# A change to a kernel

A Trainium2 kernel in raw Bass. Each change is traced through the code before it is run; then its result is given, and at the end why.

## The inputs

From the reference program:

~~~python
kernel_name = 'mk_sandwich_d2_jaxref_r8_b8f403'
~~~

The reference program's inputs, by name, type and shape:

~~~text
L0_attn_x: float32 [4, 1024, 128]
L0_attn_W_in: float32 [512, 128]
L0_attn_conv_w: float32 [256, 1, 3]
L0_attn_conv_b: float32 [256]
L0_attn_W_xproj: float32 [40, 256]
L0_attn_W_dt: float32 [256, 8]
L0_attn_b_dt: float32 [256]
L0_attn_A_log: float32 [256, 16]
L0_attn_D: float32 [256]
L0_attn_W_out: float32 [128, 256]
L0_ffn_gate_w: float32 [8, 128]
L0_ffn_W1: float32 [8, 128, 512]
L0_ffn_b1: float32 [8, 512]
L0_ffn_W2: float32 [8, 512, 128]
L0_ffn_b2: float32 [8, 128]
L0_ffn_sW1: float32 [128, 512]
L0_ffn_sb1: float32 [512]
L0_ffn_sW2: float32 [512, 128]
L0_ffn_sb2: float32 [128]
L1_attn_Wq: float32 [128, 512]
L1_attn_Wkv: float32 [128, 1024]
L1_attn_Wout: float32 [512, 128]
L1_attn_lambda_q1: float32 [32]
L1_attn_lambda_k1: float32 [32]
L1_attn_lambda_q2: float32 [32]
L1_attn_lambda_k2: float32 [32]
L1_attn_gamma: float32 [64]
L1_ffn_ln1_w: float32 [128]
L1_ffn_ln1_b: float32 [128]
L1_ffn_ln2_w: float32 [128]
L1_ffn_ln2_b: float32 [128]
L1_ffn_smha_sim: float32 [128, 8]
L1_ffn_smha_gates: float32 [8]
L1_ffn_q_proj: float32 [8, 128, 128]
L1_ffn_k_proj: float32 [8, 128, 128]
L1_ffn_v_proj: float32 [8, 128, 128]
L1_ffn_o_proj: float32 [8, 128, 128]
L1_ffn_moe_sim: float32 [128, 8]
L1_ffn_moe_gates: float32 [8]
L1_ffn_w1: float32 [8, 128, 128]
L1_ffn_w2: float32 [8, 128, 128]
~~~

## The kernel

This version passes the check below. Parts that the changes do not touch are left out, as marked.

~~~python
import math
from contextlib import ExitStack
import numpy as np
import concourse.bass as bass
from concourse import mybir
F32 = mybir.dt.float32
F16 = mybir.dt.float16
BF16 = mybir.dt.bfloat16
U32 = mybir.dt.uint32
ALU = mybir.AluOpType
ACT = mybir.ActivationFunctionType
AX = mybir.AxisListType.X
NB, T, C = 4, 1024, 128
NT = T // 128
LAMBDA_INIT = 0.8 - 0.6 * math.exp(-0.3)
PARAMS = {
    "x": (NB * T, C), "winT": (128, 512), "convw": (128, 2, 3), "convb": (128, 2),
    "wx": (128, 2, 104), "wdt": (8, 256), "bdt": (128, 2), "alog": (128, 2, 16), "dcol": (128, 2),
    "woT": (128, 2, 128),
    "gwT": (128, 8), "w1": (128, 9, 512), "b1": (128, 9, 4), "w2": (128, 9, 4, 128), "b2": (9, 128),
    "wqk": (128, 1024), "wv": (128, 512), "wout": (128, 4, 128), "lam": (4, 32), "gam": (128, 1),
    "lnp": (4, 128), "sims": (128, 2, 8), "gates": (2, 8),
# ... lines 23 to 25 left out
class Step:
    def __init__(self, queue, emit, after, sem=None):
        self.queue, self.emit, self.after, self.sem = queue, emit, after, sem
        self.awaited, self.count = False, 0
class Slot:
    def __init__(self, ap):
        self.ap, self.free = ap, []
class Ring:
    def __init__(self, aps):
        self.slots, self.n = [Slot(a) for a in aps], 0
    def take(self):
        s = self.slots[self.n % len(self.slots)]
        self.n += 1
        return s
def flat(xs):
    out = []
    for x in xs:
        if isinstance(x, (list, tuple)):
            out += flat(x)
        elif x is not None:
            out.append(x)
    return out
def program(nc, d, out, phases="MFAD"):
    ctx = ExitStack()
    with ctx:
        def sb(name, shape, dt=F32):
            return ctx.enter_context(nc.sbuf_tensor(name, shape, dt))[tuple(slice(None) for _ in shape)]
        def sem(name):
            return ctx.enter_context(nc.semaphore(name))
        ps = [ctx.enter_context(nc.psum_tensor(f"ps{i}", [128, 1024], F32)) for i in range(4)]
        bank = [Slot(ps[i // 2][:, 512 * (i % 2):512 * (i % 2) + 512]) for i in range(8)]
        queues = {q: [] for q in ("pe", "act", "dve", "pool", "sp")}
        own = {q: sem("s_" + q) for q in queues}
        def add(q, emit, *after, sem=None):
            s = Step(q, emit, flat(after), sem)
            for a in s.after:
                a.awaited = True
            queues[q].append(s)
            return s
        def mm(o, l, r, st, sp, *after):
            return add("pe", lambda e: e.matmul(o, l, r, start=st, stop=sp), *after)
        def tr(o, i, idn, *after):
            return add("pe", lambda e: e.transpose(o, i, idn), *after)
        def act(o, i, f, *after, bias=0.0, scale=1.0, acc=None):
            if f == ACT.Copy:
                return add("act", lambda e: e.activation(o, i, f, scale=scale), *after)
            return add("act", lambda e: e.activation(o, i, f, bias=bias, scale=scale, accum_out=acc), *after)
        def tt(o, a, b, op, *after, q="dve"):
            return add(q, lambda e: e.tensor_tensor(o, a, b, op), *after)
        def ts(o, a, s1, s2, op0, op1, *after, q="dve"):
            if op1 is None:
                return add(q, lambda e: e.tensor_scalar(o, a, s1, None, op0), *after)
            return add(q, lambda e: e.tensor_scalar(o, a, s1, s2, op0, op1), *after)
        def stt(o, a, s, b, op0, op1, *after):
            return add("dve", lambda e: e.scalar_tensor_tensor(out=o, in0=a, scalar=s, in1=b, op0=op0, op1=op1),
                       *after)
        def cp(o, a, *after, q="dve"):
            return add(q, lambda e: e.tensor_copy(o, a), *after)
        def red(o, a, op, *after, negate=False):
            return add("dve", lambda e: e.tensor_reduce(o, a, AX, op, negate=negate), *after)
        def recip(o, a, *after):
            return add("dve", lambda e: e.reciprocal(o, a), *after)
        def dma(o, i, s, *after, q="sp"):
            return add(q, lambda e: e.dma_start(o, i), *after, sem=s)
        def fill(o, v, *after, q="dve"):
            return add(q, lambda e: e.memset(o, v), *after)
        X = sb("X", [128, 32, 128])
        ident = sb("ident", [128, 128])
        iota8 = sb("iota8", [128, 8])
        tri = sb("tri", [128, 128])
        SEL = sb("sel", [128, 4096], BF16)
        sel = SEL[0:96, :].rearrange("p (n c) -> p n c", n=32)
        half = sb("half", [128, 3, 64])
        lnp = sb("lnp", [128, 4, 128])
        small = {}
        for k in ("convw", "convb", "wx", "bdt", "alog", "dcol", "gwT", "b1", "gam", "sims", "woT"):
            small[k] = sb(k, list(PARAMS[k]))
        wdt = sb("wdt", [104, 256])
        b2 = sb("b2", [9, 128])
# ... lines 105 to 107 left out
        BIG = sb("BIG", [128, 9216])
        WB = sb("WB", [128, 9216])
        s_x = [sem(f"s_x{b}") for b in range(NB)]
        s_c = sem("s_c")
        consts = []
        def load(dst, name, view=None):
            consts.append(dma(dst, d[name] if view is None else view, s_c))
        xin = d["x"].rearrange("(n p) c -> p n c", p=128)
        xload = [dma(X[:, 0:8, :], xin[:, 0:8, :], s_x[0])]
        load(ident[:, :], "ident")
        load(winT[:, :], "winT")
        for k in ("convw", "convb", "wx", "bdt", "alog", "dcol", "gwT", "b1", "gam", "sims", "woT"):
            ap = small[k]
            load(ap[tuple(slice(None) for _ in PARAMS[k])], k)
        load(wdt[96:104, :], "wdt")
        load(iota8[:, :], "iota8")
# ... lines 124 to 130 left out
        K = consts[-1]
        for b in range(1, NB):
            xload.append(dma(X[:, 8 * b:8 * b + 8, :], xin[:, 8 * b:8 * b + 8, :], s_x[b]))
        H0 = fill(half[:, 0, :], -0.5, q="pool")
        H1 = fill(half[:, 1, :], 0.5, q="pool")
        xtok = {b: [xload[b]] for b in range(NB)}
        st_ring = Ring([sb(f"st{i}", [128, 8, 10]) for i in range(4)])
        def layernorm(src, deps, dst, dst_free):
            n = len(src)
            s = st_ring.take()
            st, fr = s.ap, s.free
            a = [add("dve", (lambda j: lambda e: e.bn_stats(st[:, j, 0:6], src[j]))(j), deps[j], fr)
                 for j in range(n)]
            g = [add("dve", (lambda j: lambda e: e.bn_aggr(st[:, j, 6:8], st[:, j, 0:6]))(j), a[j])
                 for j in range(n)]
            e1 = ts(st[:, 0:n, 8:9], st[:, 0:n, 7:8], 1e-5, None, ALU.add, None, g[-1], q="pool")
            e2 = tt(st[:, 0:n, 9:10], st[:, 0:n, 8:9], half[:, 0, 0:n].rearrange("p (n o) -> p n o", o=1),
                    ALU.pow, e1, H0, q="pool")
            yield 3
            o = [ts(dst[j], src[j], st[:, j, 6:7], st[:, j, 9:10], ALU.subtract, ALU.mult, e2, dst_free)
                 for j in range(n)]
            s.free = [o[-1]]
            return o
        big = Ring([BIG[:, 1024 * i:1024 * i + 1024] for i in range(9)])
        ln_buf = Ring([sb(f"lnb{i}", [128, 8, 128]) for i in range(2)])
        xT_ring = Ring([sb(f"xT{i}", [128, 1024]) for i in range(2)])
        def transposes(src, deps, dstslot, banks, ev="act"):
            fr = dstslot.free
            toks = []
            n = len(src)
            for h in range((n + 3) // 4):
                bk = banks[h % len(banks)]
                m = min(4, n - 4 * h)
                t = [tr(bk.ap[:, 128 * j:128 * j + 128], src[4 * h + j], ident[:, :], deps[4 * h + j], K,
                        bk.free) for j in range(m)]
                o, i = dstslot.ap[:, 512 * h:512 * h + 128 * m], bk.ap[:, 0:128 * m]
                if ev == "act":
                    c = act(o, i, ACT.Copy, t[-1], fr)
                else:
                    c = cp(o, i, t[-1], fr)
                bk.free = [c]
                toks.append(c)
            return toks, t[-1]
        def tiles_of(b):
            return [X[:, 8 * b + j, :] for j in range(8)]
        def residual(src, deps, b, src_slots, q="dve"):
            s = ln_buf.take()
            o = yield from layernorm(src, deps, [s.ap[:, j, :] for j in range(8)], s.free)
            for sl in src_slots:
                sl.free = [o[-1]]
            r = tt(X[:, 8 * b:8 * b + 8, :], X[:, 8 * b:8 * b + 8, :], s.ap[:, :, :], ALU.add, o[-1], xtok[b], q=q)
            s.free = [r]
            xtok[b] = [r]
            return r
        MA = sb("MA", [128, 5 * 2048 + 2052])
        zs, uc, dl, du, yy = [MA[:, 2048 * i:2048 * i + 2048].rearrange("p (c t) -> p c t", c=2) for i in range(5)]
        up = MA[:, 10240:12292].rearrange("p (c t) -> p c t", c=2)
        aneg = sb("aneg", [128, 32])
        BC = sb("bc", [128, 3072], BF16)
        bc = BC[0:96, :].rearrange("p (k t) -> p k t", k=3)
        mfree = {k: [] for k in ("up", "zs", "uc", "dl", "du", "yy", "bc")}
        pad = [fill(up[:, c, k:k + 1], 0.0, q="pool") for c in range(2) for k in (0, 1025)][-1]
        a1 = act(aneg[:, :], small["alog"][:, :, :].rearrange("p c n -> p (c n)"), ACT.Exp, K)
        A_OK = ts(aneg[:, :], aneg[:, :], -1.0, None, ALU.mult, None, a1)
        S_OK = []
        for k in range(3):
            o, i = sel[32 * k:32 * k + 32, :, :], ident[32 * k:32 * k + 32, 32 * k:32 * k + 32].rearrange(
                "p (n o) -> p n o", o=1).to_broadcast([32, 32, 128])
            S_OK.append(cp(o, i, K) if k == 2 else act(o, i, ACT.Copy, K))
        done = set()
        def mamba(b):
            B = bank[0:4]
            s = ln_buf.take()
            o = yield from layernorm(tiles_of(b), [xtok[b]] * 8, [s.ap[:, j, :] for j in range(8)], s.free)
            yield 5
            xs = xT_ring.take()
            xt, last = transposes([s.ap[:, j, :] for j in range(8)], o, xs, B[0:2])
            s.free = [last]
            yield 2
            zt, ut = [], []
            k = 0
            for c in (2, 3, 0, 1):
                for h in range(2):
                    bk = B[k % 4]
                    k += 1
                    m = mm(bk.ap, winT[:, 128 * c:128 * c + 128], xs.ap[:, 512 * h:512 * h + 512], True, True,
                           xt[h], bk.free, K)
                    if c < 2:
                        t = act(up[:, c, 1 + 512 * h:513 + 512 * h], bk.ap, ACT.Copy, m, mfree["up"])
                        ut.append(t)
                    else:
                        t = act(zs[:, c - 2, 512 * h:512 * h + 512], bk.ap, ACT.Silu, m, mfree["zs"])
                        zt.append(t)
                    bk.free = [t]
                    yield 0.9
                xs.free = [m]
            cw, cb = small["convw"], small["convb"]
            cv = [big.take() for _ in range(2)]
            u = []
            for c in range(2):
                t = ts(cv[c].ap, up[:, c, 0:1024], cw[:, c, 0:1], cb[:, c:c + 1], ALU.mult, ALU.add,
                       ut[2 * c + 1], pad, cv[c].free)
                yield 1.2
                t = stt(cv[c].ap, up[:, c, 1:1025], cw[:, c, 1:2], cv[c].ap, ALU.mult, ALU.add, t)
                yield 1.2
                t = stt(cv[c].ap, up[:, c, 2:1026], cw[:, c, 2:3], cv[c].ap, ALU.mult, ALU.add, t)
                yield 1.2
                u.append(act(uc[:, c, :], cv[c].ap, ACT.Silu, t, mfree["uc"]))
                cv[c].free = [u[c]]
            mfree["up"] = [t]
            yield 1
            p0 = ps[0]
            for h in range(2):
                for c in range(2):
                    m = mm(p0[0:104, 512 * h:512 * h + 512], small["wx"][:, c, :], uc[:, c, 512 * h:512 * h + 512],
                           c == 0, c == 1, u[c], B[0].free, B[1].free)
                    yield 0.9
            r1 = big.take()
            rr = r1.ap[0:96, :]
            hi = cp(bc[:, 1, :], p0[0:96, :], m, mfree["bc"])
            dtb = big.take()
            dt = act(dtb.ap[96:104, :], p0[96:104, :], ACT.Copy, m, dtb.free)
            x1 = tt(rr, p0[0:96, :], bc[:, 1, :], ALU.subtract, hi, r1.free)
            B[0].free = B[1].free = [x1, dt]
            yield 2.2
            mid = cp(bc[:, 2, :], rr, x1)
            lo = tt(bc[:, 0, :], rr, bc[:, 2, :], ALU.subtract, mid)
            r1.free = [lo]
            yield 2
            f1 = cp(bc[32:64, 0, :], bc[32:64, 2, :], lo)
            bcok = [cp(bc[0:32, 0, :], bc[0:32, 1, :], f1)]
            dts = []
            vs, es = [], []
            for c in range(2):
# ... lines 265 to 271 left out
                t1 = act(v.ap, pp[:, :], ACT.Identity, m, v.free, bias=bd)
                t2 = act(e.ap, pp[:, :], ACT.Abs, m, e.free, bias=bd)
                bb[0].free = bb[1].free = [t2]
                vs.append((v, t1))
                es.append((e, t2))
                yield 2
            dtb.free = [m]
            yield 2
            es = [(e, act(e.ap, e.ap, ACT.Exp, t, scale=-1.0)) for e, t in es]
            us = [big.take() for _ in range(2)]
            ls = [big.take() for _ in range(2)]
            u1 = [ts(us[c].ap, es[c][0].ap, 1.0, None, ALU.add, None, es[c][1], us[c].free) for c in range(2)]
            ll = [act(ls[c].ap, us[c].ap, ACT.Ln, u1[c], ls[c].free) for c in range(2)]
            t = [stt(us[c].ap, us[c].ap, -1.0, es[c][0].ap, ALU.add, ALU.subtract, u1[c], ll[c])
                 for c in range(2)]
            yield 4
            for c in range(2):
                es[c][0].free = [t[c]]
            t = [tt(us[c].ap, ls[c].ap, us[c].ap, ALU.subtract, t[c]) for c in range(2)]
            for c in range(2):
                ls[c].free = [t[c]]
            dd = [stt(dl[:, c, :], vs[c][0].ap, 0.0, us[c].ap, ALU.max, ALU.add, t[c], vs[c][1], mfree["dl"])
                  for c in range(2)]
            yield 4
# ... lines 296 to 299 left out
            def row(n, k):
                for h in range(2):
                    m = mm(ps[k][:, 512 * h:512 * h + 512], sel[:, 16 * k + n, :], bc[:, 0, 512 * h:512 * h + 512],
                           True, True, bcok, S_OK, B[2 * k].free, B[2 * k + 1].free)
                return m
            def decay(n):
                da = [big.take() for _ in range(2)]
                return da, [act(da[c].ap, dl[:, c, :], ACT.Exp, dd[c], da[c].free, A_OK,
                                scale=aneg[:, 16 * c + n:16 * c + n + 1]) for c in range(2)]
            mb, mc, (da, ta) = row(0, 0), row(0, 1), decay(0)
            yield 2.4
            for n in range(16):
# ... lines 312 to 314 left out
                def scan(c):
                    o, a0 = db[c].ap, da[c].ap
                    return add("dve", lambda e: e.tensor_tensor_scan(o, a0, o, 0.0, ALU.mult, ALU.add),
                               ta[c], tb[c])
# ... lines 319 to 325 left out
                if n == 0:
                    th = [tt(yy[:, c, :], db[c].ap, ps[1][:, :], ALU.mult, mc, sc[c], mfree["yy"])
                          for c in range(2)]
                    yt = th
                    for c in range(2):
                        db[c].free = [th[c]]
                else:
                    th = [tt(db[c].ap, db[c].ap, ps[1][:, :], ALU.mult, mc, sc[c]) for c in range(2)]
                    yt = [tt(yy[:, c, :], yy[:, c, :], db[c].ap, ALU.add, th[c], yt[c], q="pool")
                          for c in range(2)]
                    for c in range(2):
                        db[c].free = [yt[c]]
                B[2].free = B[3].free = [th[1]]
                yield 2.2
                if n < 15:
                    mc = row(n + 1, 1)
            mfree["bc"], mfree["dl"], mfree["du"] = [mc], [ta[1]], [tb[1]]
            t = [stt(yy[:, c, :], uc[:, c, :], small["dcol"][:, c:c + 1], yy[:, c, :], ALU.mult, ALU.add, yt[c])
                 for c in range(2)]
            mfree["uc"] = [t[1]]
            yield 4
            t = [tt(yy[:, c, :], yy[:, c, :], zs[:, c, :], ALU.mult, t[c], zt) for c in range(2)]
            yield 2
            mfree["zs"] = [t[1]]
            deps = []
            for j in range(8):
                for c in range(2):
                    m = mm(ps[0][:, 128 * j:128 * j + 128], yy[:, c, 128 * j:128 * j + 128],
                           small["woT"][:, c, :], c == 0, c == 1, t[c], B[0].free, B[1].free)
                deps.append(m)
                if j % 2:
                    yield 0.9
            mfree["yy"] = [m]
            yield 2
            yield from residual([ps[0][:, 128 * j:128 * j + 128] for j in range(8)], [deps[3]] * 4 + [deps[7]] * 4, b, B[0:2])
            done.add(b)
            yield 8
        w1 = WB[:, 0:4608].rearrange("p (e f) -> p e f", e=9)
        w2 = WB[:, 4608:9216].rearrange("p (e f h) -> p e f h", e=9, f=4)
        HR = sb("HR", [128, 4096])
        OS = sb("OS", [128, 256])
        hr = Ring([HR[:, 512 * i:512 * i + 512] for i in range(8)])
        acc_r = Ring([sb(f"acc{i}", [128, 8, 128]) for i in range(1)])
        gbuf = Ring([sb(f"g{i}", [128, 8, 64]) for i in range(1)])
        gidx = Ring([sb(f"gi{i}", [128, 8, 8], U32) for i in range(2)])
        combT = sb("combT", [9, 1024])
        cfree = []
        def top2(lg, deps, out0, out1, mx, g8, free):
            gi = gidx.take()
            lt = []
            a = [add("dve", (lambda j: lambda e: e.max(mx[:, j, :], lg[:, j, :]))(j), deps, free)
                 for j in range(8)]
            lt = [add("dve", (lambda j: lambda e: e.max_index(gi.ap[:, j, :], mx[:, j, :], lg[:, j, :]))(j),
                      a[j], gi.free) for j in range(8)]
            f = cp(g8, gi.ap[:, :, :], lt)
            gi.free = [f]
            io = iota8[:, :].rearrange("p (o e) -> p o e", o=1).to_broadcast([128, 8, 8])
            r0 = tt(out0, io, g8[:, :, 0:1].to_broadcast([128, 8, 8]), ALU.is_equal, f, K)
            r1 = tt(out1, io, g8[:, :, 1:2].to_broadcast([128, 8, 8]), ALU.is_equal, f)
            return r0, r1, a
        UC = 1.1
        DC = 1.1
        def moe(b):
            MB, YB = bank[4:6], bank[6:8]
            while b not in done:
                yield 1
            s = ln_buf.take()
            o = yield from layernorm(tiles_of(b), [xtok[b]] * 8, [s.ap[:, j, :] for j in range(8)], s.free)
            yield 6
            xs = xT_ring.take()
            xt, last = transposes([s.ap[:, j, :] for j in range(8)], o, xs, MB)
            s.free = [last]
            yield 2
            bk = YB[0]
            for j in range(8):
                m = mm(bk.ap[:, 8 * j:8 * j + 8], xs.ap[:, 128 * j:128 * j + 128], small["gwT"][:, :], True, True,
                       xt, bk.free)
            gs = gbuf.take()
            g = gs.ap
            G = lambda i: g[:, :, 8 * i:8 * i + 8]
            lg = cp(G(0), bk.ap[:, 0:64].rearrange("p (j e) -> p j e", e=8), m, gs.free)
            bk.free = [lg]
            yield 2
            t0, t1, a = top2(G(0), lg, G(2), G(3), G(1), G(4), gs.free)
            r = tt(G(5)[:, :, 0:1], G(1)[:, :, 1:2], G(1)[:, :, 0:1], ALU.subtract, a)
            r = act(G(5)[:, :, 1:2], G(5)[:, :, 0:1], ACT.Exp, r)
            yield 3
            r1 = ts(G(5)[:, :, 2:3], G(5)[:, :, 1:2], 1.0, None, ALU.add, None, r)
            r2 = recip(G(5)[:, :, 3:4], G(5)[:, :, 2:3], r1)
            r3 = tt(G(5)[:, :, 4:5], G(5)[:, :, 3:4], G(5)[:, :, 1:2], ALU.mult, r2)
            c1 = tt(G(2), G(2), G(5)[:, :, 3:4].to_broadcast([128, 8, 8]), ALU.mult, r2, t0)
            c2 = tt(G(3), G(3), G(5)[:, :, 4:5].to_broadcast([128, 8, 8]), ALU.mult, r3, t1)
            c3 = tt(G(6), G(2), G(3), ALU.add, c1, c2)
            c4 = fill(G(7), 1.0, gs.free)
            comb = g[:, :, 48:57]
            for h in range(2):
                bk = YB[h]
                for j in range(4):
                    m = tr(bk.ap[0:9, 128 * j:128 * j + 128], comb[:, 4 * h + j, :], ident[:, :], c3, c4, bk.free)
                ct = act(combT[:, 512 * h:512 * h + 512], bk.ap[0:9, :], ACT.Copy, m, cfree)
                bk.free = [ct]
            yield 2
            ac = acc_r.take()
            accs = [None] * 8
            plan = [(h, e) for h in range(2) for e in (8, 0, 1, 2, 3, 4, 5, 6, 7)]
            def down(k):
                h, e = plan[k]
                hs, bk = hid.pop(k), YB[k % 2]
                for j in range(4):
                    o = bk.ap[:, 128 * j:128 * j + 128]
                    if e == 8:
                        mm(o, combT[:, 512 * h + 128 * j:512 * h + 128 * j + 128], b2[:, :], True, False, ct,
                           bk.free)
                    for f in range(4):
                        m = mm(o, hs[f][0].ap[:, 128 * j:128 * j + 128], w2[:, e, f, :], f == 0 and e != 8, f == 3,
                               hs[f][1], bk.free)
                    if j < 3:
                        yield DC
                for f in range(4):
                    hs[f][0].free = [m]
                got[k] = m
            def combine(k):
                h, e = plan[k]
                bk, m = YB[k % 2], got[k]
                if e == 8:
                    t = act(ac.ap[:, 4 * h:4 * h + 4, :], bk.ap.rearrange("p (j c) -> p j c", c=128), ACT.Copy,
                            m, ac.free)
                    for j in range(4):
                        accs[4 * h + j] = t
                else:
                    for j in range(4):
                        J = 4 * h + j
                        t = accs[J] = stt(ac.ap[:, J, :], bk.ap[:, 128 * j:128 * j + 128],
                                          G(6)[:, J, e:e + 1], ac.ap[:, J, :], ALU.mult, ALU.add, m, accs[J], c3)
                bk.free = [t]
            hid, got = {}, {}
            for k, (h, e) in enumerate(plan + [(None, None)] * 2):
                if k < 18:
                    hid[k] = []
                    for f in range(4):
                        bk = MB[f % 2]
                        m = mm(bk.ap, w1[:, e, 128 * f:128 * f + 128], xs.ap[:, 512 * h:512 * h + 512], True, True,
                               xt[h], bk.free, W_F)
                        hb = hr.take()
                        t = act(hb.ap, bk.ap, ACT.Gelu, m, hb.free, bias=small["b1"][:, e, f:f + 1])
                        bk.free = [t]
                        hid[k].append((hb, t))
                        yield UC
                    xs.free = [m]
                if k > 1:
                    combine(k - 2)
                if 1 <= k <= 18:
                    yield from down(k - 1)
                yield DC
            md = got[17]
            cfree[:] = [md]
            yield from residual([ac.ap[:, j, :] for j in range(8)], accs, b, [ac])
            gs.free = [accs[-1]]
            yield 6
        WA = {}
        wqk = WB[:, 0:1024]
        wv = WB[:, 1024:1536]
        wout = WB[:, 1536:2048].rearrange("p (c n) -> p c n", c=4)
        lsc = sb("lsc", [128, 8])
        def attention_setup():
            j1 = tt(BIG[:, 0:32], lam[:, 0, :], lam[:, 1, :], ALU.mult, K, [s.free for s in big.slots])
            j2 = tt(BIG[:, 32:64], lam[:, 2, :], lam[:, 3, :], ALU.mult)
            r1 = red(lsc[:, 0:1], BIG[:, 0:32], ALU.add, j1)
            r2 = red(lsc[:, 1:2], BIG[:, 32:64], ALU.add, j2)
            x = act(lsc[:, 2:4], lsc[:, 0:2], ACT.Exp, r1, r2)
            y = tt(lsc[:, 4:5], lsc[:, 3:4], lsc[:, 2:3], ALU.subtract, x)
            z = ts(lsc[:, 5:6], lsc[:, 4:5], -LAMBDA_INIT, None, ALU.add, None, y)
            w = ts(wout, wout, small["gam"][:, 0:1], 1.0 - LAMBDA_INIT, ALU.mult, ALU.mult, WA["w"])
            WA["lam"], WA["wout"] = z, w
            WA["free"] = [r1, r2]
        def score_operands(b, g):
            xs, xt = WA["x", b]
            st = WA["stack"].take()
            st.ready = []
            for w in range(2):
                hl = WA["hl"].take()
                hi, lo = hl.ap[:, 0, :], hl.ap[:, 1, :]
                tl = []
                sc = 32 ** -0.5 if w == 0 else 1.0
                for h in range(2):
                    bk = WA["ob"].take()
                    m = mm(bk.ap, wqk[:, 512 * w + 128 * g:512 * w + 128 * g + 128],
                           xs.ap[:, 512 * h:512 * h + 512], True, True, xt[h], bk.free, WA["w"])
                    t1 = act(hi[:, 512 * h:512 * h + 512], bk.ap, ACT.Copy, m, hl.free, scale=sc)
                    yield
                    t2 = stt(lo[:, 512 * h:512 * h + 512], bk.ap, sc, hi[:, 512 * h:512 * h + 512], ALU.mult,
                             ALU.subtract, t1)
                    bk.free = [t2]
                    tl += [t1, t2]
                    if h == 0:
                        yield
                for hh in range(4):
                    for r in range(3):
                        part = lo if r == 2 - w else hi
                        dm = dma(st.ap[32 * r:32 * r + 32, w, hh, :], part[32 * hh:32 * hh + 32, :],
                                 WA["dsem"][st.k][w], tl, st.free)
                hl.free = [dm]
                st.ready.append(dm)
                yield
            V = WA["V"].take()
            V.ready = []
            for h in range(2):
                bk = WA["ob"].take()
                for j in range(4):
                    m = mm(bk.ap[:, 128 * j:128 * j + 128], xs.ap[:, 512 * h + 128 * j:512 * h + 128 * j + 128],
                           wv[:, 128 * g:128 * g + 128], True, True, xt, bk.free)
                t = act(V.ap[:, 4 * h:4 * h + 4, :], bk.ap.rearrange("p (j n) -> p j n", j=4), ACT.Copy, m, V.free)
                bk.free = [t]
                V.ready.append(t)
                yield
                if h == 0:
                    yield
            if g == 3:
                xs.free = [m]
            WA["ops", b, g] = (st, V)
        def attention_norm(b):
            s = ln_buf.take()
            src = tiles_of(b)
            sr = st_ring.take()
            st, fr = sr.ap, sr.free
            a = []
            for j in range(8):
                a.append(add("dve", (lambda j: lambda e: e.bn_stats(st[:, j, 0:6], src[j]))(j), xtok[b], fr))
            yield
            g = [add("dve", (lambda j: lambda e: e.bn_aggr(st[:, j, 6:8], st[:, j, 0:6]))(j), a[j])
                 for j in range(8)]
            e1 = ts(st[:, :, 8:9], st[:, :, 7:8], 1e-5, None, ALU.add, None, g[-1], q="pool")
            e2 = tt(st[:, :, 9:10], st[:, :, 8:9], half[:, 0, 0:8].rearrange("p (n o) -> p n o", o=1),
                    ALU.pow, e1, H0, q="pool")
            yield
# ... lines 561 to 581 left out
            def at(u, g):
                yield u
                for _ in g:
                    yield 0
# ... lines 586 to 599 left out
            def a0(i):
                sq = WA["sq"].take()
                q[i] = [sq, tt(sq.ap, o[:, i, :], o[:, i, :], ALU.mult, ot[i], sq.free, q="pool")]
            def a1(i):
                rb = WA["rb"].take()
                sq, t = q[i]
                t = red(rb.ap[:, 0, :], sq.ap.rearrange("p (h d) -> p h d", d=64), ALU.add, t, rb.free)
                sq.free = [t]
                t = ts(rb.ap[:, 1, :], rb.ap[:, 0, :], 1.0 / 64, None, ALU.mult, None, t, q="pool")
                t = tt(rb.ap[:, 2, :], rb.ap[:, 1, :], half[:, 1, 0:8], ALU.pow, t, H1, q="pool")
                t = ts(rb.ap[:, 3, :], rb.ap[:, 2, :], 1e-8, None, ALU.add, None, t, q="pool")
                q[i] = [rb, t]
            def a2(i):
                rb, t = q[i]
                t = recip(rb.ap[:, 4, :], rb.ap[:, 3, :], t)
                t = tt(o[:, i, :].rearrange("p (h d) -> p h d", d=64), o[:, i, :].rearrange("p (h d) -> p h d", d=64),
                       rb.ap[:, 4, :].rearrange("p (h o) -> p h o", o=1).to_broadcast([128, 8, 64]), ALU.mult, t)
                rb.free = [t]
                q[i] = t
            def a3(i):
                os = WA["oT"].take()
                bk = WA["ob"].take()
                for c in range(4):
                    x = tr(bk.ap[:, 128 * c:128 * c + 128], o[:, i, 128 * c:128 * c + 128], ident[:, :], q[i], bk.free)
                tk = act(os.ap, bk.ap, ACT.Copy, x, os.free)
                bk.free = [tk]
                q[i] = [os, tk, x]
            def a4(i):
                os, tk, x = q[i]
                bk = WA["ob"].take()
                for c in range(4):
                    m = mm(bk.ap[:, 0:128], os.ap[:, 128 * c:128 * c + 128], wout[:, c, :], c == 0, c == 3, tk,
                           WA["wout"], bk.free)
                os.free = [m]
                deps.append(act(y.ap[:, i, :], bk.ap[:, 0:128], ACT.Copy, m, y.free))
                bk.free = [deps[-1]]
                q[i] = x
# ... lines 637 to 656 left out
        def attention():
# ... lines 658 to 678 left out
            def sums(n):
                r, q = rec[n], rec[n - 1]
                L = r["L"].ap
                r["r"] = q["r"] = recip(L[:, 8:12], L[:, 4:8], r["e"], q["e"])
                c = tt(L[:, 12:14], L[:, 4:6], L[:, 10:12], ALU.mult, r["r"], q="pool")
                r["c"] = q["c"] = ts(L[:, 14:16], L[:, 12:14], lsc[:, 5:6], None, ALU.mult, None, c, WA["lam"],
                                     q="pool")
            def difference(n):
                r = rec[n]
                L, P, pp = r["L"].ap, r["P"], n % 2
                a, z, c = P[0].ap, P[1].ap, L[:, 14 + pp:15 + pp]
                x = ts(z[:, W:1024], z[:, W:1024], c, None, ALU.mult, None, r["c"], q="pool")
                x = tt(a[:, W:1024], a[:, W:1024], z[:, W:1024], ALU.add, x, q="pool")
                y = stt(a[:, 0:W], z[:, 0:W], c, a[:, 0:W], ALU.mult, ALU.add, r["c"])
                P[1].free = [x, y]
                r["D"] = [y] * (W // 128) + [x] * (8 - W // 128)
            def turn(n):
                r = rec[n]
                D = r["P"][0].ap
                dt_ = r["DT"] = WA["DT"].take()
                for k in range(8):
                    x = tr(ps[2][:, 128 * k:128 * k + 128], D[:, 128 * k:128 * k + 128], ident[:, :], r["D"][k],
                           bank[4].free, bank[5].free)
                e = act(dt_.ap, ps[2][:, :], ACT.Copy, x, dt_.free)
                bank[4].free = bank[5].free = [e]
                r["tk"] = e
                r["P"][0].free = [x]
            def weigh(n):
                b, g, i, pp = units[n]
                r = rec[n]
                V = r["V"]
                ob = bank[6]
                for k in range(8):
                    y = mm(ob.ap[64 * pp:64 * pp + 64, 0:128], V.ap[:, k, 64 * pp:64 * pp + 64],
                           r["DT"].ap[:, 128 * k:128 * k + 128], k == 0, k == 7, r["tk"], V.ready, ob.free)
                r["DT"].free = [y]
                r["y"] = y
                V.free = [y]
            def gather(n):
                os = WA["os"].take()
                e = act(os.ap, bank[6].ap[:, 0:128], ACT.Copy, rec[n]["y"], rec[n - 1]["y"], os.free)
                bank[6].free = [e]
                rec[n]["os"] = (os, e)
# ... lines 722 to 743 left out
            N = len(units)
            W, TL = 768, 4
# ... lines 746 to 748 left out
            def advance(n):
                nonlocal want
                if want is None or want > n:
                    return False
                want = next(prep, None)
                return True
            def tail(odd):
                if not extra:
                    return
                b, g, (i, ob) = extra[0]
                if settled[b] <= i and i or (ob and not odd):
                    return
                v = next(g, None)
                if v is None:
                    extra.pop(0)
                else:
                    extra[0][2] = v
# ... lines 766 to 803 left out
        WD = {}
# ... lines 805 to 820 left out
        lsq = sb("lsq", [128, 64])
        def affine_ln(src, deps, w, dst, free):
            o = yield from layernorm(src, deps, [dst[:, j, :] for j in range(8)], free)
            wb = lnp[:, w:w + 1, :].to_broadcast([128, 8, 128])
            bb = lnp[:, w + 1:w + 2, :].to_broadcast([128, 8, 128])
            t = tt(dst, dst, wb, ALU.mult, o, K)
            return tt(dst, dst, bb, ALU.add, t)
        def gating(n1, dep, n1T, dT, which, bk, gs, scratch):
            g = gs.ap
            G = lambda i: g[:, :, 8 * i:8 * i + 8]
# ... lines 831 to 862 left out
        OFF = 20
        YQ = 0.9
        YA = 1.0
        YO = 0.9
        YM = 0.8
        def soft(b, k):
            R = WD["stream"][k]
# ... lines 870 to 884 left out
                def scaled(e):
                    sc = R["sc"].take()
                    ss = tt(sc.ap.rearrange("p (j c) -> p j c", c=128), n1.ap[:, 4 * h:4 * h + 4, :],
                            rw[:, 4 * h:4 * h + 4, e:e + 1].to_broadcast([128, 4, 128]), ALU.mult, rt, t1, sc.free,
                            q="pool")
                    sT = R["sT"].take()
                    tk, last = transposes([sc.ap[:, 128 * j:128 * j + 128] for j in range(4)], [ss] * 4, sT, [B[3]])
                    sc.free = [last]
                    return sT, tk
# ... lines 894 to 918 left out
            def scores(i):
                w = 128 * (i + 1)
                for h in range((w + 511) // 512):
                    ww = min(512, w - 512 * h)
                    m = mm(S0[:, 512 * h:512 * h + ww], q1.ap[:, 128 * i:128 * i + 128],
                           k1.ap[:, 512 * h:512 * h + ww], True, True, qk, b0.free, b1.free)
                return m
            rl = {}
            def weighed(i):
                z = ts(n1.ap[:, i, :], B[3].ap[:, 0:128], L[:, 24 + i:25 + i], None, ALU.mult, None, y, rl[i])
                B[3].free = [z]
                atk.append(z)
# ... lines 931 to 958 left out
            R["Lfree"] = [atk[-1]]
            xt, last = transposes(n1t, atk, xs, B[0:2])
            n1.free = [last]
            yield 1
            ht = [None] * 8
            om = {}
            for j in range(9):
                if j < 8:
                    pp = (S0, S1)[j % 2]
                    c0, c1 = B[2 * (j % 2):2 * (j % 2) + 2]
                    for h in range(2):
                        om[j] = mm(pp[:, 512 * h:512 * h + 512], xs.ap[:, 128 * j:128 * j + 128],
                                   wo3[:, 4 * h:4 * h + 4, :].rearrange("p e c -> p (e c)"), True, True, xt, c0.free,
                                   c1.free)
                        yield YO
# ... lines 974 to 979 left out
                for e in range(8):
                    t = stt(hs.ap[:, j, :], pp[:, 128 * e:128 * e + 128], rw[:, j, e:e + 1], hs.ap[:, j, :], ALU.mult,
                            ALU.add, m, t)
                c0.free = c1.free = [t]
                ht[j] = t
            xs.free = [m]
            gs.free = [t]
            t1 = yield from affine_ln(hst, ht, 2, n1.ap, n1.free)
            yield 3
            xt, last = transposes(n1t, [t1] * 8, xs, B[0:2])
            rw, rt = yield from gating(n1.ap, t1, xs.ap, xt, 1, B[2], gs, big.take())
            n1.free = [rt, last]
            yield 3
            accs = list(ht)
            plan = [(h, e) for h in range(2) for e in range(8)]
            hid, got = {}, {}
            for k in range(18):
                if k < 16:
                    h, e = plan[k]
                    bk = B[k % 2]
                    m = mm(bk.ap, w13[:, e, :], xs.ap[:, 512 * h:512 * h + 512], True, True, xt[h], bk.free)
                    hb = hr.take()
                    th = act(hb.ap, bk.ap, ACT.Gelu, m, hb.free)
                    bk.free = [th]
                    hid[k] = (hb, th)
                    xs.free = [m]
                if k > 1:
                    h, e = plan[k - 2]
                    bk = B[2 + k % 2]
                    for j in range(4):
                        J = 4 * h + j
                        accs[J] = t = stt(hs.ap[:, J, :], bk.ap[:, 128 * j:128 * j + 128], rw[:, J, e:e + 1],
                                          hs.ap[:, J, :], ALU.mult, ALU.add, got[k - 2], accs[J], rt, t1)
                    bk.free = [t]
                yield YM
                if 1 <= k <= 16:
                    h, e = plan[k - 1]
                    bk = B[2 + (k - 1) % 2]
                    hb, th = hid.pop(k - 1)
                    for j in range(4):
                        m2 = mm(bk.ap[:, 128 * j:128 * j + 128], hb.ap[:, 128 * j:128 * j + 128], w23[:, e, :], True,
                                True, th, bk.free)
                    hb.free = [m2]
                    got[k - 1] = m2
                yield YM
            gs.free = [accs[-1]]
            yield from residual(hst, accs, b, [hs])
            outs.append(dma(ov[:, 8 * b:8 * b + 8, :], X[:, 8 * b:8 * b + 8, :], s_o, xtok[b]))
            yield 3
        def run(g):
            for _ in g:
                pass
        def chain(*gs):
            for g in gs:
                yield from g
        def merge(*streams):
            live = [[t0, i, g] for i, (t0, g) in enumerate(streams)]
            while live:
                s = min(live)
                c = next(s[2], None)
                if c is None:
                    live.remove(s)
                else:
                    s[0] += c
        W_F = None
        w_sem = sem("w_sem")
        if "F" in phases:
            dma(WB[:, 0:4608], d["w1"].rearrange("p e f -> p (e f)"), w_sem)
            W_F = dma(WB[:, 4608:9216], d["w2"].rearrange("p e f h -> p (e f h)"), w_sem)
        def barrier_tokens():
            return [q[-1] for k, q in queues.items() if k != "sp" and q]
        if "M" in phases and "F" in phases:
            merge((0, chain(*(mamba(b) for b in range(NB)))), (0, chain(*(moe(b) for b in range(NB)))))
        elif "M" in phases:
            run(chain(*(mamba(b) for b in range(NB))))
        elif "F" in phases:
            done.update(range(NB))
            run(chain(*(moe(b) for b in range(NB))))
        if "A" in phases:
            bt = barrier_tokens()
            w_sem2 = sem("w_sem2")
            dma(wqk, d["wqk"], w_sem2, bt)
            dma(wv, d["wv"], w_sem2)
            WA["w"] = dma(WB[:, 1536:2048], d["wout"].rearrange("p c n -> p (c n)"), w_sem2)
            WA["dsem"] = [[sem(f"dq{i}{j}") for j in range(2)] for i in range(2)]
            def sl(ap):
                s = Slot(ap)
                s.free = list(bt)
                return s
            def rg(aps):
                r = Ring([])
                r.slots = [sl(a) for a in aps]
                return r
            stv = [BIG[:, 4096 * i:4096 * i + 4096].bitcast(F16).rearrange("p (w h t) -> p w h t", w=2, h=4)
                   for i in range(2)]
            WA["stack"] = rg(stv)
            for i, x in enumerate(WA["stack"].slots):
                x.k = i
            WA["hl"] = rg([x.bitcast(F16).rearrange("p (a t) -> p a t", a=2)
                           for x in (BIG[:, 8192:9216], WB[:, 4096:5120])])
            WA["V"] = rg([WB[:, 2048 + 1024 * i:3072 + 1024 * i].rearrange("p (j n) -> p j n", j=8) for i in range(2)])
            WA["P"] = rg([WB[:, 6144 + 1024 * i:7168 + 1024 * i] for i in range(3)]
                         + [MA[:, 1024 * i:1024 * i + 1024] for i in range(3)]
                         + [SEL[:, 2048 * i:2048 * i + 2048].bitcast(F32) for i in range(2)]
                         + [WB[:, 5120:6144], BC[:, 0:2048].bitcast(F32)])
            WA["os"] = rg([OS[:, 128 * i:128 * i + 128] for i in range(2)])
            WA["DT"] = rg([MA[:, 3072 + 1024 * i:4096 + 1024 * i] for i in range(2)])
            WA["O"] = [sl(MA[:, 5120:9216].rearrange("p (i n) -> p i n", i=8)),
                       sl(HR[:, :].rearrange("p (i n) -> p i n", i=8))]
            WA["oT"] = rg([MA[:, 9216 + 512 * i:9728 + 512 * i] for i in range(2)])
            WA["sq"] = rg([MA[:, 10240 + 512 * i:10752 + 512 * i] for i in range(2)])
            WA["rb"] = rg([MA[:, 11264 + 40 * i:11304 + 40 * i].rearrange("p (a b) -> p a b", b=8) for i in range(3)])
            WA["l"] = rg([MA[:, 11904 + 16 * i:11920 + 16 * i] for i in range(8)])
            WA["ob"] = Ring([])
            WA["ob"].slots = [bank[7]]
            attention_setup()
            WA["stack"].slots[0].free += WA["free"]
            attention()
        if "D" in phases:
            bt = barrier_tokens()
            w_sem3 = sem("w_sem3")
            dma(WB[:, 0:3072], d["wqkv3"].rearrange("p a e h -> p (a e h)"), w_sem3, bt)
            dma(WB[:, 3072:4096], d["wo3"].rearrange("p e h -> p (e h)"), w_sem3)
            dma(WB[:, 4096:5120], d["w13"].rearrange("p e h -> p (e h)"), w_sem3)
            WD["w"] = dma(WB[:, 5120:6144], d["w23"].rearrange("p e h -> p (e h)"), w_sem3)
            def sl(ap):
                s = Slot(ap)
                s.free = list(bt)
                return s
            def rg(aps):
                r = Ring([])
                r.slots = [sl(a) for a in aps]
                return r
            for s in big.slots + hr.slots:
                s.free = s.free + list(bt)
            j8 = lambda ap: ap.rearrange("p (j c) -> p j c", c=128)
            big.slots = big.slots[0:2]
            at_ = lambda k: BIG[:, 1024 * k:1024 * k + 1024]
            WD["stream"] = []
            for k in range(2):
# ... lines 1120 to 1127 left out
                r["Lfree"] = bt
                r["xT"] = xT_ring.slots[k]
                WD["stream"].append(r)
            WD["P"] = rg([WB[:, 6144:7168], WB[:, 7168:8192]])
            WD["PT"] = rg([WB[:, 8192:9216], at_(6)])
            experts_setup()
            s_o = sem("s_o")
            ov = out.rearrange("(n p) c -> p n c", p=128)
            outs = []
            merge((0, chain(soft(0, 0), soft(2, 0))), (OFF, chain(soft(1, 1), soft(3, 1))))
        else:
            s_o = sem("s_o")
            ov = out.rearrange("(n p) c -> p n c", p=128)
# ... lines 1141 to 1151 left out
        def play(q, e):
            seen = {}
            for s in queues[q]:
# ... lines 1155 to 1164 left out
                if s.sem is not None:
                    ins.then_inc(s.sem, 16)
                elif s.awaited:
                    ins.then_inc(own[q], 1)
        @block.tensor
        def _(e):
            play("pe", e)
        @block.scalar
        def _(e):
            play("act", e)
        @block.vector
        def _(e):
            play("dve", e)
        @block.gpsimd
        def _(e):
            play("pool", e)
        @block.sync
        def _(e):
            play("sp", e)
            e.wait_ge(s_o, 16 * len(outs))
def layout(i):
    a = {k: np.asarray(v) for k, v in i.items()}
# ... lines 1187 to 1220 left out
def kernel(**inputs):
    import concourse.bacc as _bacc
    from concourse.bass_utils import run_bass_kernel_spmd as _run
    nc = _bacc.Bacc("TRN2", target_bir_lowering=False, num_devices=1)
    arrays = layout(inputs)
    d = {k: nc.dram_tensor(k + "_dram", v.shape, mybir.dt.from_np(v.dtype), kind="ExternalInput").ap()
         for k, v in arrays.items()}
    o = nc.dram_tensor("out_dram", (NB * T, C), F32, kind="ExternalOutput").ap()
    program(nc, d, o)
    r = _run(nc, [{k + "_dram": v for k, v in arrays.items()}], core_ids=[0])
    return r.results[0]["out_dram"].reshape(NB, T, C)
~~~

## The check

Each version is built for the chip and then run in the instruction-level simulator with its race detector on. The run must end, and the outputs must be finite and agree with the reference within bounds. A version can fail by a data race, a semaphore race, a deadlock, NaN or inf, wrong values, a read of memory that it has not written, or a refusal by the build. The simulator fills memory that was never written with NaN and refuses most reads of bytes that still belong to an earlier tile.

## Change 1, to the kernel above

~~~diff
--- before.py
+++ after.py
@@ -171,6 +171,28 @@
                 bk.free = [c]
                 toks.append(c)
             return toks, t[-1]
+        def split(hi, lo, src, scale, deps, free):
+            t1 = act(hi, src, ACT.Copy, deps, free, scale=scale)
+            return t1, stt(lo, src, scale, hi, ALU.mult, ALU.subtract, t1)
+        def transposes_split(src, deps, dst, free, banks):
+            toks = []
+            n = len(src)
+            for h in range((n + 3) // 4):
+                bk = banks[h % len(banks)]
+                m = min(4, n - 4 * h)
+                t = [tr(bk.ap[:, 128 * j:128 * j + 128], src[4 * h + j], ident[:, :], deps[4 * h + j], K,
+                        bk.free) for j in range(m)]
+                c = slice(512 * h, 512 * h + 128 * m)
+                t1, t2 = split(dst[:, 0, c], dst[:, 1, c], bk.ap[:, 0:128 * m], XS, t[-1], free)
+                bk.free = [t2]
+                toks.append([t1, t2])
+            return toks, t[-1]
+        def product(o, w, x, st, sp, *after):
+            mm(o, w[0], x[0], st, False, *after)
+            mm(o, w[0], x[1], False, False, *after)
+            return mm(o, w[1], x[0], False, sp, *after)
+        XS, WS = 16.0, 256.0
+        BACK = 1.0 / (XS * WS)
         def tiles_of(b):
             return [X[:, 8 * b + j, :] for j in range(8)]
         def residual(src, deps, b, src_slots, q="dve"):
@@ -360,7 +382,8 @@
             yield from residual([ps[0][:, 128 * j:128 * j + 128] for j in range(8)], [deps[3]] * 4 + [deps[7]] * 4, b, B[0:2])
             done.add(b)
             yield 8
-        w1 = WB[:, 0:4608].rearrange("p (e f) -> p e f", e=9)
+        w1 = WB[:, 0:4608].bitcast(F16).rearrange("p (a e f) -> p a e f", a=2, e=9)
+        gw = sb("gw", [128, 2, 8], F16)
         w2 = WB[:, 4608:9216].rearrange("p (e f h) -> p e f h", e=9, f=4)
         HR = sb("HR", [128, 4096])
         OS = sb("OS", [128, 256])
@@ -393,17 +416,19 @@
             o = yield from layernorm(tiles_of(b), [xtok[b]] * 8, [s.ap[:, j, :] for j in range(8)], s.free)
             yield 6
             xs = xT_ring.take()
-            xt, last = transposes([s.ap[:, j, :] for j in range(8)], o, xs, MB)
+            xp = xs.ap.bitcast(F16).rearrange("p (a t) -> p a t", a=2)
+            xt, last = transposes_split([s.ap[:, j, :] for j in range(8)], o, xp, xs.free, MB)
             s.free = [last]
             yield 2
             bk = YB[0]
             for j in range(8):
-                m = mm(bk.ap[:, 8 * j:8 * j + 8], xs.ap[:, 128 * j:128 * j + 128], small["gwT"][:, :], True, True,
-                       xt, bk.free)
+                c = slice(128 * j, 128 * j + 128)
+                m = product(bk.ap[:, 8 * j:8 * j + 8], (xp[:, 0, c], xp[:, 1, c]), (gw[:, 0, :], gw[:, 1, :]), True,
+                            True, xt, WF, bk.free)
             gs = gbuf.take()
             g = gs.ap
             G = lambda i: g[:, :, 8 * i:8 * i + 8]
-            lg = cp(G(0), bk.ap[:, 0:64].rearrange("p (j e) -> p j e", e=8), m, gs.free)
+            lg = ts(G(0), bk.ap[:, 0:64].rearrange("p (j e) -> p j e", e=8), BACK, None, ALU.mult, None, m, gs.free)
             bk.free = [lg]
             yield 2
             t0, t1, a = top2(G(0), lg, G(2), G(3), G(1), G(4), gs.free)
@@ -464,10 +489,11 @@
                     hid[k] = []
                     for f in range(4):
                         bk = MB[f % 2]
-                        m = mm(bk.ap, w1[:, e, 128 * f:128 * f + 128], xs.ap[:, 512 * h:512 * h + 512], True, True,
-                               xt[h], bk.free, W_F)
+                        c, x = slice(128 * f, 128 * f + 128), slice(512 * h, 512 * h + 512)
+                        m = product(bk.ap, (w1[:, 0, e, c], w1[:, 1, e, c]), (xp[:, 0, x], xp[:, 1, x]), True, True,
+                                    xt[h], bk.free, WF, W_F)
                         hb = hr.take()
-                        t = act(hb.ap, bk.ap, ACT.Gelu, m, hb.free, bias=small["b1"][:, e, f:f + 1])
+                        t = act(hb.ap, bk.ap, ACT.Gelu, m, hb.free, bias=small["b1"][:, e, f:f + 1], scale=BACK)
                         bk.free = [t]
                         hid[k].append((hb, t))
                         yield UC
@@ -1042,10 +1068,18 @@
                 else:
                     s[0] += c
         W_F = None
-        w_sem = sem("w_sem")
+        w_sem, w2_sem = sem("w_sem"), sem("w2_sem")
         if "F" in phases:
-            dma(WB[:, 0:4608], d["w1"].rearrange("p e f -> p (e f)"), w_sem)
-            W_F = dma(WB[:, 4608:9216], d["w2"].rearrange("p e f h -> p (e f h)"), w_sem)
+            w1d = d["w1"].rearrange("p e f -> p (e f)")
+            dma(HR[:, :], w1d[:, 0:4096], w_sem)
+            last = dma(acc_r.slots[0].ap.rearrange("p j c -> p (j c)")[:, 0:512], w1d[:, 4096:4608], w_sem)
+            WF = []
+            for e in range(9):
+                src = hr.slots[e].ap if e < 8 else acc_r.slots[0].ap.rearrange("p j c -> p (j c)")[:, 0:512]
+                WF += split(w1[:, 0, e, :], w1[:, 1, e, :], src, WS, last, None)
+                (hr.slots[e] if e < 8 else acc_r.slots[0]).free = [WF[-1]]
+            WF += split(gw[:, 0, :], gw[:, 1, :], small["gwT"][:, :], WS, K, None)
+            W_F = dma(WB[:, 4608:9216], d["w2"].rearrange("p e f h -> p (e f h)"), w2_sem)
         def barrier_tokens():
             return [q[-1] for k, q in queues.items() if k != "sp" and q]
         if "M" in phases and "F" in phases:
~~~

### Trace

1. Hunks in diff order.
- Helpers: `split`, `transposes_split`, `product`, and constants `XS`, `WS`, `BACK`. They touch a PSUM bank, ACT, DVE and PE.
- `w1` becomes an F16 view of `WB[:, 0:4608]`, shape [128, 2, 9, 512]. New SBUF tensor `gw`, [128, 2, 8] F16.
- `moe` front: `xp` is an F16 view of an `xT_ring` slot, banks 4 and 5 (`MB`). Gate logits go to bank 6 as three-matmul products, and `lg` rescales.
- `moe` up projection: three matmuls per bank, and Gelu gets `scale=BACK`.
- Loading: `w1` arrives in `HR` and `acc0` and is split into the F16 `w1`, `gwT` is split into `gw`, and `w2` moves to `w2_sem`.

2. Shapes. `WB[:, 0:4608].bitcast(F16)` gives 9216 elements, and 2·9·512 = 9216. The high half ends at byte 9216 and the low half at byte 18432, which is where `WB[:, 4608:]` (w2) starts. `xs.ap.bitcast(F16)` gives 2048 = 2·1024. With h=1, `c = slice(512, 1024)` stays inside t. The largest `w1[:, 1, e, c]` index is e=8, c=384:512, in range.

3. Space. `gw` adds 2·8·2 = 32 bytes per partition. The printed allocations sum as follows: X 16384, ident/iota8/tri 1056, SEL 8192, half 768, lnp 2048, the `small` group 2276, wdt 1024, b2 512, BIG and WB 73728, st 1280, lnb 8192, xT 8192, MA 49168, aneg 128, BC 6144, HR 16384, OS 1024, acc 4096, g 2048, gi 512, combT 4096, lsc 32, lsq 256. With winT (2048) and lam (512) taken at their listed shapes, the total is 210100, and with `gw` 210132. The Trainium skill (SBUF) gives about 208 KiB usable. The margin is about 2,700 bytes, minus whatever left-out lines allocate. The exact total cannot be formed, but the growth is 32 bytes.

4. Who writes `HR` and `acc0` before they are read? `dma(HR[:, :], w1d[:, 0:4096], w_sem)` fills experts 0 to 7 and `last` fills expert 8's 512 columns of `acc0`. Each adds 16 to `w_sem`, so the wait on `last` is for 32 if `play` (partly left out) counts per semaphore. Could other increments meet 32? Only these two DMAs use `w_sem` now, because w2 has `w2_sem`, so 32 needs both in full. This closes.

5. First trips of the split loop. e=0: `src = HR[:, 0:512]`, ACT waits for `last` and writes `w1[:, 0, 0, :]`. DVE then waits for t1 and writes `w1[:, 1, 0, :]`. The DVE read of `src` is ordered after the DMA through ACT's own wait. e=4 uses HR[:, 2048:2560]. e=8 takes `acc0` columns 0:512. Then `gw` waits for `K`, which follows the `gwT` load on `s_c`. All destinations are `WB` or `gw`, which nothing has used yet. DVE inputs are two SBUF tensors that both start at partition 0, so no mixed-quadrant case arises.

6. Can an early `hr` or `acc` user overwrite a staged weight? Each staged slot gets `.free = [WF[-1]]`, the DVE step, which itself follows the ACT reader. `hb = hr.take()` starts at slot 0, and Gelu waits for `hb.free`. The expert-8 `combine` waits for `ac.free`, the e=8 step. Generators run only after these assignments, so the values are in place when read. Closed.

7. Name resolution. `WF`, `gw`, `XS` and `WS` are locals of `program`, bound before any generator body executes. `WF += split(...)` extends a list by a tuple. The target `(hr.slots[e] if e < 8 else acc_r.slots[0]).free` is a legal attribute target. The lambdas in `act`, `stt` and `mm` capture function arguments, so the loop variable `e` cannot rebind them.

8. `transposes_split` in `moe`. h=0: four fp32 transposes into bank 4 after `deps`, `K`, `bk.free`. ACT reads the bank with scale 16 and writes `xp[:, 0, 0:512]`, waiting for `t[-1]` and `xs.free`. DVE reads bank 4 afterwards through `t1` and writes `xp[:, 1, 0:512]`. h=1 uses bank 5. The two readers of one bank are serialized by t1, so the PSUM collision case in the Trainium skill (PSUM) does not occur. `bk.free = [t2]` holds the next PE writer until both reads are done. Only one DVE input is PSUM, and the F16 outputs are in SBUF, so the 4-byte PSUM write rule is not involved.

9. The xT slot passes between `mamba` (fp32 view) and `moe` (F16 view). Is the DVE low-half write ordered after the earlier PE readers? It follows t1, which waits for `xs.free = [m]`. In the other direction, `mamba`'s ACT write waits for `m` of the last up product. That PE stream waited on `xt[h]`, now `[t1, t2]`, before reading, and on both halves by the gate's `xt`. No `yield` was added or removed, so the order of `take()` calls in `merge` is unchanged. Closed.

10. Gate products. For j=0: start with high·high, then two accumulating matmuls onto the same columns 0:8. j=1 starts on columns 8:16 and clears the bank's bits, but group 0 is already finished in PE order. j=7 is the same at 56:64. No two groups are open together. Each triple has `st=True` only on its first matmul. Operands: stationary [128, 128] F16, moving [128, 8] F16, output fp32. `lg` waits for the third matmul of j=7, and PE completes matmuls in order.

11. Up products. k=0, f=0: bank 4, 512 columns, flags (True, False), (False, False), (False, True). `bk.free` gates the first. Gelu waits for the third. Middle k=9 begins h=1, `x = 512:1024`, `xt[1]`. Last k=17, e=7, f=3 uses bank 5, and `xs.free = [m]` is the third matmul.

12. Did w2 lose a wait? `down` names no weight token. The first up product carries `WF, W_F`, so PE waits for `w2_sem` at 16 before any `down` on the same queue. The expert-8 `down(0)` comes at k=1, after that. Closed.

13. Values. XS·WS = 4096, and `BACK` is exactly 2^-12. Gelu computes func(scale·in + bias), so the bias stays unscaled, which is right. The gate is multiplied by `BACK` before `top2`. The dropped low·low term is about 2^-22 relative. F16 overflow would need an input above about 4094 or a weight above about 255, which normalised rows and ordinary weights do not reach. The weight values are set in left-out code, so a very close gate tie cannot be excluded.

14. Phase change. `wqk` overwrites the `w1` region after `bt`, which holds the last PE, ACT, DVE and Pool steps, all later than the split writes and product reads. `HR` in attention starts with `free = list(bt)` too. One semaphore is added. Every new wait names a step emitted earlier, so no cycle can form.

15. Weighing. No certain fault was found. The riskiest new access is the staging of `w1` in the `hr` and `acc` slots, closed by `.free = [WF[-1]]`. Residual risks are a near-tie in expert choice and the unseen part of the SBUF total. The forecast is that the version passes.

Verdict before the run: it passes the check (chance of passing: 90 in 100).

### Result

The version passed the check.

## Why change 1 passed

A near version failed with a semaphore race:

~~~text
SemaphoreRace: Activation (I-12412) waits for semaphore $110 w_sem >= 32, which can be met by SP (I-25983) (incremented it to 16), SP (I-25984) (incremented it to 32) and also by SP (I-25984) (incremented it to 32), SP (I-25985) (incremented it to 48): on hardware the wait may pass after either.
~~~

From that version to this one:

~~~diff
--- before.py
+++ after.py
@@ -1069,5 +1069,5 @@
                     s[0] += c
         W_F = None
-        w_sem = sem("w_sem")
+        w_sem, w2_sem = sem("w_sem"), sem("w2_sem")
         if "F" in phases:
             w1d = d["w1"].rearrange("p e f -> p (e f)")
@@ -1080,5 +1080,5 @@
                 (hr.slots[e] if e < 8 else acc_r.slots[0]).free = [WF[-1]]
             WF += split(gw[:, 0, :], gw[:, 1, :], small["gwT"][:, :], WS, K, None)
-            W_F = dma(WB[:, 4608:9216], d["w2"].rearrange("p e f h -> p (e f h)"), w_sem)
+            W_F = dma(WB[:, 4608:9216], d["w2"].rearrange("p e f h -> p (e f h)"), w2_sem)
         def barrier_tokens():
             return [q[-1] for k, q in queues.items() if k != "sp" and q]
~~~

The easiest place to break is the staging of `w1`. Two DMAs, into `HR` and into `acc_r.slots[0]`, each use `then_inc(s.sem, 16)` on `w_sem`, and the ACT copies in `split` wait for `last`, the second, at 32. `w_sem, w2_sem = sem("w_sem"), sem("w2_sem")` together with `W_F = dma(..., w2_sem)` keeps that count exact: no third DMA can contribute, so 32 needs both transfers in full.

In the near version the w2 load also used `w_sem`. Its message names Activation waiting for `w_sem >= 32` and SP I-25983, I-25984 and I-25985 taking it to 16, 32 and 48. I-25985 is the w2 load: the code puts three DMAs on `w_sem` in that version, and w2 is the third. Nothing orders it behind the ACT wait or behind the two increments that the wait counts, so its increments can fill the count while staged weights are missing.

The deciding rule comes from the message, and the Trainium skill (DMA: Bandwidth & Descriptors) agrees: engines finish independently, and DMAs in flight on one semaphore can pass a wait early. Two in-flight DMAs may share `w_sem` here because the only wait is for their full sum.

Reuse of the staging slots is held by `.free = [WF[-1]]`. The w2 data is held by `W_F` on the up products, ahead of every `down` on the PE queue.

On a chip. No chip run of this version is shown, and a pass in the simulator leaves that open.

The trace in hindsight. Step 4 decided it: it counted the DMAs on `w_sem` and tied 32 to both transfers, with w2 on its own semaphore. Steps 6 and 12 closed slot reuse and the w2 wait.

Step 4 rested on the left-out part of `play`. Step 3 rested on listed shapes for winT and lam and could not form the full total. Step 13 left the weight values and a close gate tie open. The result settles these for the build and the tested inputs: the space fits, and the values agree within bounds. The final ranking named slot staging as riskiest, while the near version broke at the semaphore that step 4 had already closed.

To carry over. When a change makes an engine wait partway through a series of DMAs, list every DMA that increments that semaphore: the waited value must need every increment that is ordered neither after the wait nor after the increments it counts, otherwise the later load needs such an order or its own semaphore.
